# A change to a kernel

A Trainium2 kernel in raw Bass. Each change is traced through the code before it is run; then its result is given, and at the end why.

## The inputs

The reference program's inputs, by name, type and shape:

~~~text
L0_attn_x: float32 [4, 512, 128]
L0_attn_norm_w: float32 [128]
L0_attn_norm_b: float32 [128]
L0_attn_in_proj_w: float32 [772, 128]
L0_attn_conv_w: float32 [512, 4]
L0_attn_conv_b: float32 [512]
L0_attn_dt_bias: float32 [4]
L0_attn_A_log: float32 [4]
L0_attn_D: float32 [4]
L0_attn_rms_w: float32 [256]
L0_attn_out_proj_w: float32 [128, 256]
L0_ffn_gate_w: float32 [8, 128]
L0_ffn_w1: float32 [8, 128, 128]
L0_ffn_b1: float32 [8, 128]
L0_ffn_w2: float32 [8, 128, 128]
L0_ffn_b2: float32 [8, 128]
L0_ffn_w3: float32 [8, 128, 128]
L0_ffn_b3: float32 [8, 128]
L0_ffn_sw1: float32 [256, 128]
L0_ffn_sw2: float32 [256, 128]
L0_ffn_sw3: float32 [128, 256]
L0_c: float32 [4, 128]
L0_wmod: float32 [128, 768]
L1_attn_W_q: float32 [128, 128]
L1_attn_W_k: float32 [128, 128]
L1_attn_W_v: float32 [128, 128]
L1_attn_W_o: float32 [128, 128]
L1_ffn_Wr: float32 [128, 8]
L1_ffn_W1: float32 [8, 128, 512]
L1_ffn_W2: float32 [8, 512, 128]
L1_c: float32 [4, 128]
L1_wmod: float32 [128, 768]
~~~

## The kernel

This version passes the check below. Parts that the changes do not touch are left out, as marked.

~~~python
from contextlib import ExitStack
import concourse.bass as bass
from concourse import mybir
F32 = mybir.dt.float32
BF16 = mybir.dt.bfloat16
ALU = mybir.AluOpType
ACT = mybir.ActivationFunctionType
AX_X = mybir.AxisListType.X
P = 128
B, S, D = 4, 512, 128
TPB = S // P
NT = B * TPB
NTOK = B * S
EPS = 1e-5
DI, HEADS, HP = 256, 4, 64
TAPS = 4
E0, E1 = 8, 8
HID = 512
NH, DK = 16, 8
QG = NH // 4
PIECES = 6
KR = 2 * PIECES * DK
NBLK = NT + E1 - 1
KM = KR + 6
VW = DK + 1
ATT_SCALE = float(DK) ** -0.5
DENSE = B * E0
NEG = -1e30
MOD1_BANK = (5, 6, 7, 1)
Z_BANK = (0, 1, 6, 7)
# ... lines 31 to 43 left out
def offsets(fields):
    out, at = {}, 0
# ... lines 46 to 49 left out
def adaln_kernel(nc, x_in, mixw_in, moe0_in, attn_in, moe1_in, const_in, b3_in, bconst_in, kones_in, out, stop=9):
    with ExitStack() as ctx:
# ... lines 52 to 54 left out
        def sem(name):
            if name not in sems:
                sems[name] = ctx.enter_context(nc.semaphore(name))
            return sems[name]
        ps = ctx.enter_context(nc.psum_tensor("ps", [P, 8, 512], F32))
# ... lines 60 to 72 left out
        ident, identb = w["ident"], w["identb"]
        x = sb("x", [P, NT, D])
        xn = sb("xn", [P, NT, D])
        hT = sb("hT", [P, NTOK])
        siluc = sb("siluc", [P, 8])
        modT = sb("modT", [P, 6, 2, B])
        mod0 = sb("mod0", [P, B, 3 * D])
        mod1 = sb("mod1", [P, B, 4 * D])
# ... lines 81 to 84 left out
        LN = 5
        st = sb("st", [P, LN, NT, 6])
# ... lines 87 to 93 stand in the diff
                self.room, self.size, self.at = room, size, 0
            def take(self, n, dt=F32):
                words = n if dt == F32 else n // 2
                v = self.room[:, self.at:self.at + words]
                self.at += words
                assert self.at <= self.size, self.at
                return v if dt == F32 else v.bitcast(dt)
        ar = Area(arena, ARENA)
# ... lines 102 to 112 left out
            return v.rearrange("p (k h s) -> p k h s", k=2, h=HEADS)
        dtv = ar.take(8 * NT * HEADS).rearrange("p (i t h) -> p i t h", i=8, h=HEADS)
# ... lines 115 to 120 stand in the diff
        X = heads(ar.take(2 * DI))
        Xd = heads(ar.take(2 * DI))
# ... lines 123 to 129 left out
        ar = Area(arena, ARENA)
# ... lines 131 to 134 left out
        later = ar.at
# ... lines 136 to 138 left out
        xm = ar.take(2 * S).rearrange("p (k t) -> p k t", k=2)
        gT = ar.take(4 * S).rearrange("p (k t) -> p k t", k=4)
# ... lines 141 to 155 stand in the diff
        qk = used.take(2 * S).rearrange("p (k t) -> p k t", k=2)
        junk = used.take(2 * S, BF16).rearrange("p (k t) -> p k t", k=2)
# ... lines 158 to 164 left out
        ot = used.take(S)
        rden = ar.take(16).rearrange("p (q j) -> p q j", q=4)
# ... lines 167 to 178 stand in the diff
        nblk = ar.take(4 * E1).rearrange("p (i e) -> p i e", i=4)
        blk = ar.take(NBLK * E1).rearrange("p (j e) -> p j e", e=E1)
        blk1 = ar.take(NBLK).rearrange("p (j e) -> p j e", e=1)
        expert_at = sb("expert_at", [P, NBLK], mybir.dt.int32)
        pos = ar.take(NT).rearrange("p (t e) -> p t e", e=1)
        posu = sb("posu", [P, NT], mybir.dt.uint32)
        slots_x = nc.dram_tensor("slots_x", (NBLK * P, D), F32, kind="Internal").ap()
        slots_y = nc.dram_tensor("slots_y", (NBLK * P, D), F32, kind="Internal").ap()
# ... lines 187 to 199 left out
        for it in range(-2, 17):
# ... lines 201 to 220 left out
        @block.sync
        def _(sp):
# ... lines 223 to 228 stand in the diff
            sp.wait_ge(sem("pool_const"), 3)
            sp.dma_start(slots_x.rearrange("(j p) d -> p j d", p=P), zeros[:, :].unsqueeze(1)
# ... lines 231 to 237 stand in the diff
                for k in range(2):
                    sp.dma_start(kaug[KR:KM, k, :, :], kones_in).then_inc(sem("k_ones"), 16)
                def parts_out(b, a):
                    sp.wait_ge(sem("parts"), 2 * b + a + 1)
                    sp.dma_start(qkd[b, a], pc[:, a]).then_inc(sem(f"parts_out{a}"), 16)
                def relayout(b, a):
                    sp.wait_ge(sem(f"parts_out{a}"), 16 * (b + 1))
                    if b >= 2 and a == 0:
                        sp.wait_ge(sem("pv"), 8 * 4 * (b - 1))
                    for hh in range(2):
                        for c in range(PIECES):
                            rows = slice((hh * PIECES + c) * DK, (hh * PIECES + c + 1) * DK)
# ... lines 250 to 252 left out
                            sp.dma_start(dst, src).then_inc(sem(f"aug{b % 2}"), 16)
# ... lines 254 to 257 left out
                for s in range(NT):
                    sp.wait_ge(sem("mT"), s + 1)
                    b, g = divmod(s, QG)
                    if g == 0 and b >= 2:
                        sp.wait_ge(sem("pv"), 32 * (b - 1))
# ... lines 263 to 283 left out
            for b in range(B):
                sp.wait_ge(sem("x4"), b + 1)
                ts = slice(TPB * b, TPB * (b + 1))
                sp.dma_start(out[:, ts, :], x[:, ts, :]).then_inc(sem("stored"), 16)
            sp.wait_ge(sem("stored"), 16 * B)
        def ln_stats(v, k, src, b):
            for t in range(TPB * b, TPB * (b + 1)):
                v.bn_stats(st[:, k, t, :], src[:, t, :]).then_inc(sem("ln_stats"), 1)
        def ln_moments(v, k, b):
            v.wait_ge(sem("ln_stats"), NT * k + TPB * (b + 1))
            for t in range(TPB * b, TPB * (b + 1)):
                v.bn_aggr(mv[:, k, t, :], st[:, k, t, :]).then_inc(sem("ln_moments"), 1)
        def ln_rstd(pool, k, b):
            ts = slice(TPB * b, TPB * (b + 1))
            pool.wait_ge(sem("ln_moments"), NT * k + TPB * (b + 1))
            if k == 0:
                pool.tensor_scalar(nmean[:, ts], mv[:, k, ts, 0], -1.0, None, ALU.mult)
            pool.tensor_scalar(rs[:, k, ts], mv[:, k, ts, 1], EPS, None, ALU.add).then_inc(sem("ln_var"), 1)
            pool.wait_ge(sem("ln_var"), B * k + b + 1)
            pool.tensor_tensor(rs[:, k, ts], rs[:, k, ts], neghalf[:, ts], ALU.pow).then_inc(sem("ln_rstd"), 1)
        def ln_apply(v, k, src, dst, b):
            v.wait_ge(sem("ln_rstd"), B * k + b + 1)
            for t in range(TPB * b, TPB * (b + 1)):
                v.tensor_scalar(dst[:, t, :], src[:, t, :], mv[:, k, t, 0:1], rs[:, k, t:t + 1],
                                ALU.subtract, ALU.mult).then_inc(sem("ln_out"), 1)
        @block.gpsimd
        def _(pool):
# ... lines 311 to 313 left out
            pool.wait_ge(sem("pool_const"), 2)
            for b in range(B):
# ... lines 316 to 321 stand in the diff
            for i in range(NT + 3):
                if i < NT:
# ... lines 324 to 327 left out
                    x3 = xs[:, t, :].rearrange("p (h e) -> p h e", h=HEADS)
                    pool.wait_ge(sem("xs_tok"), 3 * (t // TPB + 1))
                    pool.tensor_tensor(X[:, k], x3, dtv[:, 7, t, :].unsqueeze(2).to_broadcast([P, HEADS, HP]),
                                       ALU.mult).then_inc(sem("X"), 1)
                    pool.tensor_tensor(Dx[:, k], x3, w["D"].unsqueeze(2).to_broadcast([P, HEADS, HP]),
                                       ALU.mult).then_inc(sem("Dx"), 1)
# ... lines 334 to 339 left out
                if 0 <= i - 2 < NT:
                    t = i - 2
                    pool.wait_ge(sem("ssq"), t + 1)
                    pool.tensor_scalar(rr[:, t:t + 1], ssq[:, t:t + 1], 1.0 / DI, EPS, ALU.mult,
                                       ALU.add).then_inc(sem("msq"), 1)
                    pool.wait_ge(sem("msq"), t + 1)
                    pool.tensor_tensor(rr[:, t:t + 1], rr[:, t:t + 1], neghalf[:, 0:1], ALU.pow)\
                        .then_inc(sem("rms"), 1)
                if 0 <= i - 3:
# ... lines 349 to 375 stand in the diff
                pool.wait_ge(sem("pr"), i + 1)
                if e == 0:
                    pool.tensor_copy(yacc[:, ts], pr[:, i % 2, :]).then_inc(sem("yacc"), 1)
                else:
                    pool.wait_ge(sem("yacc"), i)
                    pool.tensor_tensor(yacc[:, ts], yacc[:, ts], pr[:, i % 2, :], ALU.add).then_inc(sem("yacc"), 1)
            if stop == 2:
# ... lines 383 to 396 stand in the diff
                    if i >= 2:
                        pool.wait_ge(sem("parts"), i - 1)
                    pool.tensor_tensor(qk[:, a, :], ropet[:, 2 * a, :], ropet[:, 2 * a + 1, :], ALU.add)\
                        .then_inc(sem("qk"), 1)
                for i in (2 * b, 2 * b + 1):
                    a = i % 2
                    pool.wait_ge(sem("part_hi"), i + 1)
                    pool.tensor_tensor(qk[:, a, :], qk[:, a, :], pc[:, a, 0, :], ALU.subtract).then_inc(sem("res"), 1)
                for i in (2 * b, 2 * b + 1):
                    a = i % 2
                    pool.wait_ge(sem("part_mid"), i + 1)
# ... lines 408 to 414 stand in the diff
                pool.wait_ge(sem("slots_clear"), 16)
                for t in range(NT):
                    pool.indirect_dma_start(out=slots_x[:, :], out_offset=bass.IndirectOffsetOnAxis(
                        ap=posu[:, t:t + 1], axis=0), in_=xn[:, t, :], in_offset=None).then_inc(sem("scattered"), 16)
                pool.wait_ge(sem("ys_out"), 16 * len(BLOCK_GROUPS))
                for t in range(NT):
                    pool.indirect_dma_start(out=yt[:, t, :], out_offset=None, in_=slots_y[:, :],
                                            in_offset=bass.IndirectOffsetOnAxis(ap=posu[:, t:t + 1], axis=0))\
                        .then_inc(sem(f"gathered{t // TPB}"), 16)
        @block.scalar
        def _(act):
            act.wait_ge(sem("ld_mixw"), 16)
            act.activation(siluc[:, :], w["cT"], ACT.Silu).then_inc(sem("siluc"), 1)
            for b in range(B):
                act.wait_ge(sem("ln_rstd"), b + 1)
# ... lines 430 to 436 left out
            for b in range(B):
                act.wait_ge(sem("mod0_ps"), b + 1)
                act.activation(mod0[:, b, :], ps[:, 1 + b, 0:384], ACT.Identity).then_inc(sem("mod0"), 1)
            for b in range(B):
                act.wait_ge(sem("mod1_ps"), b + 1)
                act.activation(mod1[:, b, :], ps[:, MOD1_BANK[b], :], ACT.Identity).then_inc(sem("mod0"), 1)
            for b in range(B):
                act.wait_ge(sem("xnT_ps"), b + 1)
                act.activation(hT[:, b * S:(b + 1) * S], ps[:, 6 + b % 2, :], ACT.Identity,
                               scale=w["norm_w"], bias=w["norm_b"]).then_inc(sem("hT"), 1)
            def to_tokens(b):
                for c in range(3):
# ... lines 449 to 451 left out
                    ts = slice(TPB * b, TPB * (b + 1))
                    dst = xs[:, ts, c * P:(c + 1) * P] if c < 2 else Bt[:, ts, :]
                    act.activation(dst, src, ACT.Identity).then_inc(sem("xs_tok"), 1)
            for b in range(B):
                for c in range(4):
# ... lines 457 to 459 left out
                    act.activation(acc[:, c, :], ps[:, c, :], ACT.Identity, scale=w["conv_w"][:, 4 * c + 3:4 * c + 4],
                                   bias=w["conv_b"][:, c:c + 1]).then_inc(sem("conv_last_tap"), 1)
# ... lines 462 to 479 left out
            def decays(t):
                k = t % 2
                if t >= 2:
                    act.wait_ge(sem("seg_ps"), t - 1)
                for hh in range(HEADS):
                    act.activation(ua[:, k, hh, :], w["tri"], ACT.Identity, scale=av[:, t, hh:hh + 1])\
                        .then_inc(sem("ua"), 1)
            decays(0)
            for i in range(NT + 2):
                if i < NT:
                    t, k = i, i % 2
                    if t + 1 < NT:
# ... lines 492 to 497 left out
                if 0 <= i - 2:
# ... lines 499 to 502 left out
                    act.activation(yT[:, k].rearrange("p a s -> p (a s)"), ps[:, 6, k * 256:(k + 1) * 256],
                                   ACT.Identity).then_inc(sem("yT"), 1)
                    if t >= 1:
                        act.wait_ge(sem("ssq"), t)
                    act.activation(ysq[:, :], y[:, k, :], ACT.Square, accum_out=ssq[:, t:t + 1])\
# ... lines 508 to 517 stand in the diff
            act.wait_ge(sem("gate_shifted"), 1)
            act.activation(rt[:, 1], rt[:, 0], ACT.Exp).then_inc(sem("gate_exp"), 1)
            for i in range(32):
                n, e = divmod(i, E0)
                act.wait_ge(sem("p1_ps"), i + 1)
                if i >= 2:
                    act.wait_ge(sem("p2_ps"), i - 1)
                act.activation(gT[:, i % 2, :], ps[:, 2 + i % 2, :], ACT.Silu, bias=w["b1"][:, e:e + 1])\
# ... lines 526 to 529 left out
                act.activation(s3[:, i % 2, :], ps[:, 4 + i % 2, :], ACT.Identity).then_inc(sem("s3"), 1)
            for j in range(8):
                act.wait_ge(sem("sa_ps"), j + 1)
                if j >= 2:
                    act.wait_ge(sem("sg"), j - 1)
                else:
                    act.wait_ge(sem("p2_ps"), 31 + j)
# ... lines 537 to 543 stand in the diff
                    act.wait_ge(sem(f"parts_out{a}"), 16 * b)
                act.activation(pc[:, a, 0, :], qk[:, a, :], ACT.Identity).then_inc(sem("part_hi"), 1)
            def part_mid(b, a):
                act.wait_ge(sem("res"), 2 * b + a + 1)
                act.activation(pc[:, a, 1, :], qk[:, a, :], ACT.Identity).then_inc(sem("part_mid"), 1)
            def probs(u):
# ... lines 550 to 555 left out
                act.activation(pt[:, u % 3, :, 0:n], ps[:, 4 + 2 * k:6 + 2 * k, 0:n], ACT.Exp,
                               scale=ATT_SCALE).then_inc(sem("probs"), 1)
# ... lines 558 to 562 left out
            for it in range(-2, 17):
                for i in range(8):
                    if 0 <= it < 16:
                        probs(8 * it + i)
                    if i == 1 and it >= 1:
                        s = it - 1
                        act.wait_ge(sem("pv"), 8 * (s + 1))
                        if s >= 1:
                            act.wait_ge(sem("at"), s)
                        act.activation(ot[:, :], ps[:, 3, :], ACT.Identity).then_inc(sem("ot"), 1)
# ... lines 573 to 579 left out
                    if i == 5 and it >= 4 and it % 4 == 0:
                        k = ring_read(act, "aT", it // 4 - 1)
                        act.activation(aT[:, :], ps[:, k, :], ACT.Identity).then_inc(sem("aT"), 1)
# ... lines 583 to 588 left out
            for b in range(B):
                act.wait_ge(sem("xnT_ps"), B * 3 + b + 1)
                act.activation(hT[:, b * S:(b + 1) * S], ps[:, 6 + b % 2, :], ACT.Identity).then_inc(sem("hT"), 1)
            act.wait_ge(sem("top_diff"), 1)
            act.activation(rt[:, 10, :, 0], rt[:, 9, :, 0], ACT.Exp).then_inc(sem("top_exp"), 1)
# ... lines 594 to 600 stand in the diff
            v.wait_ge(sem("ld_x"), 16)
            for b in range(B + 1):
                if b < B:
                    ln_stats(v, 0, x, b)
                if b >= 1:
                    ln_moments(v, 0, b - 1)
            v.wait_ge(sem("modT_ps"), 1)
            n = [0]
            def step(ins):
                n[0] += 1
                ins.then_inc(sem("mod_step"), 1)
                v.wait_ge(sem("mod_step"), n[0])
# ... lines 613 to 618 left out
            v.tensor_scalar(g, g, 2.0, None, ALU.mult).then_inc(sem("modT"), 1)
            v.tensor_scalar(modT[:, 1:5:3], modT[:, 1:5:3], 1.0, None, ALU.add).then_inc(sem("modT"), 1)
            for i in range(B + 3):
                if i < B:
                    b, ts = i, slice(TPB * i, TPB * (i + 1))
                    v.wait_ge(sem("h_normed"), TPB * (b + 1))
                    v.wait_ge(sem("mod0"), b + 1)
                    v.tensor_tensor(h[:, ts, :], h[:, ts, :], mod0[:, b, D:2 * D].unsqueeze(1)
                                    .to_broadcast([P, TPB, D]), ALU.mult).then_inc(sem("h_scaled"), 1)
                if 0 <= i - 1 < B:
                    b, ts = i - 1, slice(TPB * (i - 1), TPB * i)
# ... lines 630 to 701 left out
            for i in range(NT + 3):
# ... lines 703 to 738 left out
                if 0 <= t < NT:
# ... lines 740 to 746 left out
                    v.tensor_tensor(y3, yd, Dx[:, k], ALU.add).then_inc(sem("y_a"), 1)
                    if c > 0:
                        v.tensor_tensor(Yo[:, :, :], yo, bc(eact[:, 0, t, :]), ALU.mult).then_inc(sem("y_b"), 1)
                if u >= 0:
                    v.wait_ge(sem("o_ps"), u + 1)
                    v.wait_ge(sem("rms"), u + 1)
                    if u >= 2:
                        v.wait_ge(sem("x1"), u - 1)
                    v.scalar_tensor_tensor(out=o[:, l, :], in0=ps[:, 7, P * (1 + l):P * (2 + l)],
                                           scalar=rr[:, u:u + 1], in1=h[:, u, :], op0=ALU.mult,
                                           op1=ALU.add).then_inc(sem("o_sum"), 1)
                if 0 <= t < NT:
                    v.wait_ge(sem("y_a"), t + 1)
                    if c > 0:
                        v.wait_ge(sem("y_b"), 2 * (3 * b + c - 1) + 1)
                        v.tensor_tensor(y3, y3, Yo[:, :, :], ALU.add).then_inc(sem("y_b"), 1)
# ... lines 763 to 766 left out
                if 0 <= t < NT:
                    if c > 0:
# ... lines 769 to 782 stand in the diff
            def rstep(ins):
                nr[0] += 1
                ins.then_inc(sem("route"), 1)
                v.wait_ge(sem("route"), nr[0])
            def bc8(a):
                return a.to_broadcast([P, NT, 8])
            iota = w["iota"].unsqueeze(1).to_broadcast([P, NT, 8])
            def first_of_largest(src, top, hot, tmp, tmp1):
# ... lines 791 to 798 left out
            v.tensor_tensor(q[0], logits, bc8(one[2]), ALU.subtract).then_inc(sem("gate_shifted"), 1)
# ... lines 800 to 828 left out
            def product(i):
                e = i % E0
                v.wait_ge(sem("p2_ps"), i + 1)
                v.wait_ge(sem("s3"), i + 1)
                if i >= 2:
                    v.wait_ge(sem("yacc"), i - 1)
                v.scalar_tensor_tensor(out=pr[:, i % 2, :], in0=ps[:, 6 + i % 2, :], scalar=w["b2"][:, e:e + 1],
                                       in1=s3[:, i % 2, :], op0=ALU.add, op1=ALU.mult).then_inc(sem("pr"), 1)
            masked(0, "wbc_ps", ("p3_ps", 1), 0, "xm")
            for i in range(32):
                if i + 1 < 32:
                    masked(i + 1, "wbc_ps", ("p3_ps", 1), 0, "xm")
                if i >= 1:
# ... lines 842 to 874 stand in the diff
                    v.wait_ge(sem("qk"), 2 * (b - 1) + j // 2 + 1)
                v.tensor_tensor(ropet[:, j, :], ps[:, k, :], w[("cos", "sin")[j % 2]], ALU.mult)\
# ... lines 877 to 884 left out
            def maximum(s, i):
# ... lines 886 to 892 left out
                v.tensor_tensor_reduce(out=junk[:, i % 2, 0:n], in0=ps[:, k, 0:n], in1=w["mask"][:, (3 - qt) * P:4 * P],
                                       scale=1.0, scalar=3 * NEG, op0=ALU.add, op1=ALU.max,
                                       accum_out=mx[:, s % 2, qt, j:j + 1]).then_inc(sem("mx"), 1)
            def max_parts(s, step):
# ... lines 897 to 899 left out
                else:
                    v.wait_ge(sem("m_parts"), 4 * s + step)
                if step == 0:
                    ins = v.tensor_scalar(mpc[:, k, :, :, 0], mx[:, k], -1.0, None, ALU.mult)
                elif step == 1:
                    ins = v.scalar_tensor_tensor(out=mres[:, :, :], in0=mx[:, k], scalar=-1.0, in1=mpc[:, k, :, :, 0],
                                                 op0=ALU.mult, op1=ALU.subtract)
                elif step == 2:
                    ins = v.tensor_copy(mpc[:, k, :, :, 1], mres[:, :, :])
                else:
                    ins = v.tensor_tensor(mpc[:, k, :, :, 2], mres[:, :, :], mpc[:, k, :, :, 1], ALU.subtract)
                ins.then_inc(sem("m_parts"), 1)
            def o_norm(s):
# ... lines 913 to 916 left out
                    v.wait_ge(sem("at"), s)
# ... lines 918 to 921 left out
                v.tensor_tensor(at[:, :, 4 * g:4 * g + 4, :], o4[:, :, :, 0:DK],
                                rden[:, :, :].unsqueeze(3).to_broadcast([P, 4, 4, DK]), ALU.mult).then_inc(sem("at"), 1)
            def attn_out(b):
                k = ring_read(v, "ao", b)
                tt = slice(TPB * b, TPB * (b + 1))
                v.tensor_tensor(ao[:, :].rearrange("p (t d) -> p t d", t=TPB),
                                ps[:, k, :].rearrange("p (t d) -> p t d", t=TPB),
                                mod1[:, b, 0:D].unsqueeze(1).to_broadcast([P, TPB, D]), ALU.mult).then_inc(sem("ao"), 1)
                v.wait_ge(sem("ao"), b + 1)
                v.tensor_tensor(x[:, tt, :], x[:, tt, :], ao[:, :].rearrange("p (t d) -> p t d", t=TPB), ALU.add)\
                    .then_inc(sem("x3"), 1)
# ... lines 933 to 936 left out
            for it in range(-2, 17):
                for i in range(8):
# ... lines 939 to 949 left out
                        attn_out(it // 4 - 1)
                    if it in (2, 6) and i % 2 == 0:
# ... lines 952 to 975 stand in the diff
            v.wait_ge(sem("rank_ps"), 1)
            d = [dp[:, i] for i in range(6)]
            flat = [dp[:, i].rearrange("p e t -> p (e t)") for i in range(6)]
            rank = ps[:, 7, 0:NT * E1].rearrange("p (e t) -> p e t", e=E1)
            rstep(v.tensor_copy(flat[0], ps[:, 7, NT * E1:2 * NT * E1]))
            rstep(v.tensor_tensor_scan(flat[1], w["segment"], flat[0], 0.0, ALU.mult, ALU.add))
            rstep(v.tensor_tensor(d[2], d[1][:, :, NT - 1:NT].to_broadcast([P, E1, NT]),
                                  w["full"].unsqueeze(1).to_broadcast([P, E1, NT]), ALU.is_gt))
# ... lines 984 to 992 left out
            v.tensor_scalar(posu[:, :], pos[:, :, 0], -1.0, None, ALU.add).then_inc(sem("posu"), 1)
            rstep(v.tensor_tensor(blk[:, :, :], nblk[:, 1, :].unsqueeze(1).to_broadcast([P, NBLK, E1]),
                                  w["block"].unsqueeze(2).to_broadcast([P, NBLK, E1]), ALU.is_le))
            rstep(v.tensor_reduce(blk1, blk[:, :, :], AX_X, ALU.add))
            v.tensor_scalar(expert_at[:, :], blk1[:, :, 0], float(E1 - 1), float(HID), ALU.min, ALU.mult)\
                .then_inc(sem("expert_at"), 1)
            rstep(v.scalar_tensor_tensor(out=q[6], in0=q[5], scalar=NEG, in1=q[4], op0=ALU.mult, op1=ALU.add))
            rstep(v.tensor_reduce(one[8], q[6], AX_X, ALU.max))
            v.tensor_tensor(rt[:, 9, :, 0], rt[:, 8, :, 0], rt[:, 2, :, 0], ALU.subtract).then_inc(sem("top_diff"), 1)
# ... lines 1002 to 1008 stand in the diff
                    if j >= 2:
                        v.wait_ge(sem("p1_ps"), DENSE + j - 1)
# ... lines 1011 to 1022 stand in the diff
            for b in range(B):
                ts = slice(TPB * b, TPB * (b + 1))
                v.wait_ge(sem(f"gathered{b}"), 16 * TPB)
                for t in range(TPB * b, TPB * (b + 1)):
                    v.scalar_tensor_tensor(out=yt[:, t, :], in0=yt[:, t, :], scalar=wtop[:, t:t + 1],
                                           in1=mod1[:, b, 3 * D:4 * D], op0=ALU.mult, op1=ALU.mult)\
                        .then_inc(sem("y_weighted"), 1)
                v.wait_ge(sem("y_weighted"), TPB * (b + 1))
                v.tensor_tensor(x[:, ts, :], x[:, ts, :], yt[:, ts, :], ALU.add).then_inc(sem("x4"), 1)
        @block.tensor
        def _(pe):
# ... lines 1034 to 1041 left out
            pe.wait_ge(sem("modT"), 2)
            for b in range(B):
                for n, c in enumerate((0, 1, 2)):
                    mm = pe.matmul(ps[:, 1 + b, n * D:(n + 1) * D], modT[:, c, 0, b:b + 1].to_broadcast([P, P]), ident,
                                   start=True, stop=True)
                mm.then_inc(sem("mod0_ps"), 1)
            for b in range(B):
                if b == 3:
                    pe.wait_ge(sem("mod0"), 1)
                for n, c in enumerate((2, 3, 4, 5)):
# ... lines 1052 to 1063 stand in the diff
                transposes(1, b)
            def to_tokens(b):
                for c in range(3):
# ... lines 1067 to 1070 left out
                    elif m == 1:
# ... lines 1072 to 1076 left out
            for b in range(B):
                pe.wait_ge(sem("hT"), b + 1)
# ... lines 1079 to 1091 left out
                if b == 0:
                    pe.wait_ge(sem("hT"), B)
# ... lines 1094 to 1173 left out
                    pe.wait_ge(sem("hT"), B * (k - 1) + b + 1)
# ... lines 1175 to 1188 left out
            pe.wait_ge(sem("x1"), NT)
# ... lines 1190 to 1193 left out
            pe.wait_ge(sem("b3_step"), 8)
# ... lines 1195 to 1202 left out
            def expert_in(i):
                n, e = divmod(i, E0)
                pe.wait_ge(sem("xm"), i + 1)
# ... lines 1206 to 1208 left out
                pe.matmul(ps[:, 2 + i % 2, :], w["w1"][:, e * D:(e + 1) * D], xm[:, i % 2, :], start=True,
                          stop=True).then_inc(sem("p1_ps"), 1)
# ... lines 1211 to 1213 left out
            def expert_out(i):
# ... lines 1215 to 1218 left out
                pe.matmul(ps[:, 6 + i % 2, :], w["w2"][:, e * D:(e + 1) * D], gT[:, i % 2, :], start=True,
                          stop=True).then_inc(sem("p2_ps"), 1)
# ... lines 1221 to 1232 left out
            def shared_out(j):
                n, i = divmod(j, 2)
                pe.wait_ge(sem("sg"), j + 1)
                if j == 0:
# ... lines 1237 to 1269 stand in the diff
                n = ring_at[item]
                if n >= RING:
# ... lines 1272 to 1274 left out
            def project(b, j):
                k = ring_bank("rope", b, j)
                pe.matmul(ps[:, k, :], w[("wq", "wqs", "wk", "wks")[j]], hT[:, b * S:(b + 1) * S], start=True,
# ... lines 1278 to 1285 left out
            def scores(s, i):
# ... lines 1287 to 1293 left out
                pe.matmul(ps[:, k, 0:n], qaug[0:KR, b % 2, 2 * g + j // 2, qt * P:(qt + 1) * P],
                          kaug[0:KR, b % 2, 4 * g + j, 0:n], start=True, stop=True).then_inc(sem("ring_ps"), 1)
# ... lines 1296 to 1302 left out
            def scores_T(u):
# ... lines 1304 to 1311 left out
                for hh in range(2):
                    bank = 4 + 2 * (u % 2) + hh
# ... lines 1314 to 1339 left out
                pe.wait_ge(sem("at"), 4 * (b + 1))
# ... lines 1341 to 1381 left out
            for b in range(B):
                pe.wait_ge(sem("h4"), b + 1)
# ... lines 1384 to 1386 left out
            hot = rt[:, 5].rearrange("p t e -> p e t")
            pe.matmul(ps[:, 7, 0:NT * E1], w["tri"], hot, start=True, stop=True)
# ... lines 1389 to 1395 stand in the diff
                        if js.start == j:
                            pe.wait_ge(sem(f"ld_blocks{c}"), 16)
                    if j >= 2:
                        pe.wait_ge(sem("xT"), j - 1)
                    pe.transpose(ps[:, 2 + j % 2, 0:P], xb[:, j, :], ident).then_inc(sem("xT_ps"), 1)
                if 0 <= i < NBLK:
                    j = i
                    at_w[j] = pe.value_load(expert_at[0:1, j:j + 1], min_val=0, max_val=(E1 - 1) * HID)
# ... lines 1404 to 1428 stand in the diff
    import numpy as np
    k = np.arange(P)
# ... lines 1431 to 1462 left out
def lay_out(i):
    import numpy as np
    a = {k: np.asarray(v) for k, v in i.items()}
    def rows(v):
# ... lines 1467 to 1520 left out
~~~

## The check

Each version is built for the chip and then run in the instruction-level simulator with its race detector on. The run must end, and the outputs must be finite and agree with the reference within bounds. A version can fail by a data race, a semaphore race, a deadlock, NaN or inf, wrong values, a read of memory that it has not written, or a refusal by the build. The simulator fills memory that was never written with NaN and refuses most reads of bytes that still belong to an earlier tile. The race detector takes semaphore waits and drains, with what follows from them, as order. Queue order serves between TensorE's matmuls and transposes, except in the row-tile case below; on another engine it does not order a compute instruction's write after an earlier compute instruction's read, whatever the distance. It also counts as data races, when nothing orders them, two engines on one PSUM bank and 32-partition quadrant, reads included; two matmuls from different row tiles of one tiling mode into one bank and quadrant; and two Pool instructions in which different Q7 cores both read or both write the same 16 partitions, the cores being counted from each operand's start partition. A wait on an engine's compute instruction covers its earlier compute instructions. Most reads of SBUF or PSUM bytes last written under another tensor's name are refused, padding included.

## Change 1, to the kernel above

~~~diff
--- before.py
+++ after.py
@@ -87,7 +87,8 @@
         mv = sb("mv", [P, LN, NT, 2])
         rs = sb("rs", [P, LN, NT])
         nmean = sb("nmean", [P, NT])
-        ARENA = 30720
+        ARENA = 30728
+        KAUG = ARENA - NH * S
         arena = sb("arena", [P, ARENA])
         class Area:
             def __init__(self, room, size):
@@ -115,6 +116,9 @@
         av = ar.take(NT * HEADS).rearrange("p (t h) -> p t h", h=HEADS)
         eact = ar.take(2 * NT * HEADS).rearrange("p (i t h) -> p i t h", i=2, h=HEADS)
         ua = heads(ar.take(2 * HEADS * P))
+        b3f = arena[:, ar.at - 1024:ar.at]
+        b3r = arena[:, ar.at:ar.at + 1024]
+        b3c = arena[:, ar.at + 1024:ar.at + 1024 + 1536].bitcast(BF16).rearrange("p (i c) -> p i c", i=3)
         L = heads(ar.take(2 * HEADS * P))
         M = heads(ar.take(2 * HEADS * P))
         Gm = ar.take(2 * P).rearrange("p (k s) -> p k s", k=2)
@@ -141,15 +145,12 @@
         s3 = ar.take(2 * S).rearrange("p (k t) -> p k t", k=2)
         pr = ar.take(2 * S).rearrange("p (k t) -> p k t", k=2)
         yacc = ar.take(NTOK)
-        b3f = ar.take(1024)
-        b3r = ar.take(1024)
-        b3c = ar.take(3 * 1024, BF16).rearrange("p (i c) -> p i c", i=3)
+        assert ar.at <= KAUG
         b3p = sb("b3p", [P, E0, D], BF16)
-        top = ar.at
         wtop = sb("wtop", [P, NT])
         ar.at = later
         qaug = ar.take(2 * 8 * S, BF16).rearrange("p (k a t) -> p k a t", k=2, a=8)
-        kaug = ar.take(2 * NH * S, BF16).rearrange("p (k a t) -> p k a t", k=2, a=NH)
+        kaug = arena[:, KAUG:ARENA].bitcast(BF16).rearrange("p (k a t) -> p k a t", k=2, a=NH)
         va = ar.take(2 * TPB * NH * 32).rearrange("p (k t h d) -> p k t h d", k=2, t=TPB, h=NH)
         used = Area(packed["moe0"], offsets(PACKS["moe0"])[1])
         ropet = used.take(4 * S).rearrange("p (k t) -> p k t", k=4)
@@ -167,12 +168,12 @@
         at = ar.take(TPB * D).rearrange("p (q h d) -> p q h d", q=TPB, h=NH)
         aT = used.take(S)
         ao = used.take(S)
+        assert ar.at <= KAUG
         ar.at = later
         ar.take(12 * NT * 8)
         xb = ar.take(NBLK * D).rearrange("p (j d) -> p j d", d=D)
         xT = ar.take(2 * P).rearrange("p (k s) -> p k s", k=2)
         gs = ar.take(2 * HID).rearrange("p (k h) -> p k h", k=2)
-        gsT = ar.take(2 * HID).rearrange("p (k h) -> p k h", k=2)
         ys = ar.take(NBLK * D).rearrange("p (j d) -> p j d", d=D)
         yt = ar.take(NT * D).rearrange("p (t d) -> p t d", d=D)
         dp = ar.take(6 * NT * E1).rearrange("p (i e t) -> p i e t", i=6, e=E1)
@@ -223,6 +224,7 @@
             sp.dma_start(x[:, :, :], x_in).then_inc(sem("ld_x"), 16)
             sp.dma_start(packed["mixw"][:, :], mixw_in).then_inc(sem("ld_mixw"), 16)
             sp.dma_start(packed["const"][:, :], const_in).then_inc(sem("ld_const"), 16)
+            sp.dma_start(b3f[:, :], b3_in.rearrange("p e d -> p (e d)")).then_inc(sem("ld_b3"), 16)
             sp.dma_start(bconst[:, :], bconst_in).then_inc(sem("ld_bconst"), 16)
             sp.dma_start(packed["moe0"][:, :], moe0_in).then_inc(sem("ld_moe0"), 16)
             sp.dma_start(packed["attn"][:, :], attn_in).then_inc(sem("ld_attn"), 16)
@@ -231,7 +233,6 @@
                          .to_broadcast([P, NBLK, D])).then_inc(sem("slots_clear"), 16)
             if stop >= 2:
                 sp.wait_ge(sem("x1"), NT)
-                sp.dma_start(b3f[:, :], b3_in.rearrange("p e d -> p (e d)")).then_inc(sem("ld_b3"), 16)
                 sp.dma_start(packed["moe1"][:, :], moe1_in).then_inc(sem("ld_moe1"), 16)
             if stop >= 3:
                 sp.wait_ge(sem("kaug_clear"), 1)
@@ -316,6 +317,20 @@
                 ln_rstd(pool, 0, b)
             for b in range(B):
                 ln_rstd(pool, 1, b)
+            pool.wait_ge(sem("ld_b3"), 16)
+            m = [0]
+            def step(ins):
+                m[0] += 1
+                ins.then_inc(sem("b3_step"), 1)
+                pool.wait_ge(sem("b3_step"), m[0])
+            step(pool.memset(b3p[:, :, :], 0.0))
+            step(pool.tensor_copy(b3c[:, 0], b3f[:, :]))
+            step(pool.tensor_tensor(b3r[:, :], b3f[:, :], b3c[:, 0], ALU.subtract))
+            step(pool.tensor_copy(b3c[:, 1], b3r[:, :]))
+            step(pool.tensor_tensor(b3c[:, 2], b3r[:, :], b3c[:, 1], ALU.subtract))
+            for i in range(3):
+                rows = slice(32 * (i + 1), 32 * (i + 2))
+                step(pool.tensor_copy(b3p[rows].rearrange("p e d -> p (e d)"), b3c[rows, i]))
             pool.wait_ge(sem("ld_const"), 16)
             pool.wait_ge(sem("ld_mixw"), 16)
             pool.wait_ge(sem("decay_in"), 1)
@@ -349,27 +364,15 @@
                     t = i - 3
                     pool.wait_ge(sem("o_gated"), t + 1)
                     pool.tensor_tensor(x[:, t, :], x[:, t, :], o[:, t % 2, :], ALU.add).then_inc(sem("x1"), 1)
+                if i >= 9 and i % TPB == 1:
+                    ln_rstd(pool, 2, i // TPB - 2)
             if stop == 1:
                 pool.wait_ge(sem("x1"), NT)
                 pool.nop().then_inc(sem("x_final"), NT)
                 return
-            for b in range(B):
-                ln_rstd(pool, 2, b)
-            pool.wait_ge(sem("ld_b3"), 16)
+            ln_rstd(pool, 2, B - 1)
             pool.memset(wp[:, :, :], 0.0).then_inc(sem("wp_clear"), 1)
-            m = [0]
-            def step(ins):
-                m[0] += 1
-                ins.then_inc(sem("b3_step"), 1)
-                pool.wait_ge(sem("b3_step"), m[0])
-            step(pool.memset(b3p[:, :, :], 0.0))
-            step(pool.tensor_copy(b3c[:, 0], b3f[:, :]))
-            step(pool.tensor_tensor(b3r[:, :], b3f[:, :], b3c[:, 0], ALU.subtract))
-            step(pool.tensor_copy(b3c[:, 1], b3r[:, :]))
-            step(pool.tensor_tensor(b3c[:, 2], b3r[:, :], b3c[:, 1], ALU.subtract))
-            for i in range(3):
-                rows = slice(32 * (i + 1), 32 * (i + 2))
-                step(pool.tensor_copy(b3p[rows].rearrange("p e d -> p (e d)"), b3c[rows, i]))
+            pool.memset(kaug[:, :, :, :], 0.0).then_inc(sem("kaug_clear"), 1)
             for i in range(32):
                 n, e = divmod(i, E0)
                 ts = slice(n * S, (n + 1) * S)
@@ -383,14 +386,15 @@
                 pool.wait_ge(sem("x2"), B)
                 pool.nop().then_inc(sem("x_final"), B)
                 return
+            for b in range(B):
+                ln_rstd(pool, 3, b)
             pool.wait_ge(sem("x2"), B)
-            pool.memset(kaug[:, :, :, :], 0.0).then_inc(sem("kaug_clear"), 1)
             pool.memset(va[:, :, :, :, :], 0.0).then_inc(sem("va_clear"), 1)
             pool.wait_ge(sem("va_clear"), 1)
             pool.memset(va[:, :, :, :, DK:DK + 1], 1.0).then_inc(sem("va_clear"), 1)
             for b in range(B):
-                ln_rstd(pool, 3, b)
-            for b in range(B):
+                if b == 3:
+                    ln_rstd(pool, 4, 0)
                 for i in (2 * b, 2 * b + 1):
                     a = i % 2
                     pool.wait_ge(sem("rope"), 2 * (i + 1))
@@ -408,7 +412,7 @@
                     pool.tensor_tensor(pc[:, a, 2, :], qk[:, a, :], pc[:, a, 1, :], ALU.subtract)\
                         .then_inc(sem("parts"), 1)
             if stop > 3:
-                for b in range(B):
+                for b in range(1, B):
                     ln_rstd(pool, 4, b)
                 pool.wait_ge(sem("posu"), 1)
                 pool.wait_ge(sem("h4"), B)
@@ -508,10 +512,10 @@
                         .then_inc(sem("ssq"), 1)
             if stop == 1:
                 return
-            def hT_evac(k, layer, scale, bias):
+            def hT_evac(k, layer, scale, bias, bank=6):
                 for b in range(B):
                     act.wait_ge(sem("xnT_ps"), B * (k - 1) + b + 1)
-                    act.activation(hT[:, b * S:(b + 1) * S], ps[:, 6 + b % 2, :], ACT.Identity,
+                    act.activation(hT[:, b * S:(b + 1) * S], ps[:, bank + b % 2, :], ACT.Identity,
                                    scale=modT[:, scale, layer, b:b + 1], bias=modT[:, bias, layer, b:b + 1])\
                         .then_inc(sem("hT"), 1)
             hT_evac(2, 0, 4, 3)
@@ -537,7 +541,7 @@
                 act.activation(gT[:, j % 2, :], ps[:, 2 + j % 2, :], ACT.Silu).then_inc(sem("sh"), 1)
             if stop == 2:
                 return
-            hT_evac(3, 1, 1, 0)
+            hT_evac(3, 1, 1, 0, bank=2)
             def part_hi(b, a):
                 act.wait_ge(sem("qk"), 2 * b + a + 1)
                 if b >= 1:
@@ -594,7 +598,7 @@
             for j in range(NBLK):
                 act.wait_ge(sem("p1_ps"), DENSE + j + 1)
                 if j >= 2:
-                    act.wait_ge(sem("gsT_ps"), j - 1)
+                    act.wait_ge(sem("p2_ps"), DENSE + j - 1)
                 act.activation(gs[:, j % 2, :], ps[:, j % 2, :], ACT.Gelu).then_inc(sem("h1"), 1)
         @block.vector
         def _(v):
@@ -769,14 +773,21 @@
                         v.wait_ge(sem("y_b"), 2 * (3 * b + c - 1) + 2)
                     v.wait_ge(sem("sz"), 2 * (b + 1))
                     v.tensor_tensor(y[:, k, :], y[:, k, :], sz[:, t, :], ALU.mult).then_inc(sem("y_gated"), 1)
+                if i >= 8:
+                    b = i // TPB - 2
+                    if i % TPB == 0:
+                        v.wait_ge(sem("x1"), TPB * (b + 1))
+                        ln_stats(v, 2, x, b)
+                    elif i % TPB == 1:
+                        ln_moments(v, 2, b)
+                    elif i % TPB == 2:
+                        ln_apply(v, 2, x, xn, b)
             if stop == 1:
                 return
-            for b in range(B):
-                v.wait_ge(sem("x1"), TPB * (b + 1))
-                ln_stats(v, 2, x, b)
-                ln_moments(v, 2, b)
-            for b in range(B):
-                ln_apply(v, 2, x, xn, b)
+            v.wait_ge(sem("x1"), NT)
+            ln_stats(v, 2, x, B - 1)
+            ln_moments(v, 2, B - 1)
+            ln_apply(v, 2, x, xn, B - 1)
             q = [rt[:, i] for i in range(12)]
             one = [rt[:, i, :, 0:1] for i in range(12)]
             nr = [0]
@@ -842,33 +853,56 @@
                     product(i - 1)
             product(31)
             v.wait_ge(sem("p3_ps"), 32)
-            for j in range(8):
-                v.wait_ge(sem("sh"), j + 1)
-                v.wait_ge(sem("sb_ps"), j + 1)
-                if j >= 2:
-                    v.wait_ge(sem("z_acc"), j - 1)
-                v.tensor_tensor(xm[:, j % 2, :], ps[:, 4 + j % 2, :], gT[:, j % 2, :], ALU.mult).then_inc(sem("sg"), 1)
-            for n in range(B):
-                ts = slice(n * S, (n + 1) * S)
-                v.wait_ge(sem("z_acc"), 2 * (n + 1))
-                v.wait_ge(sem("yacc"), 8 * (n + 1))
-                v.tensor_tensor(yacc[:, ts], yacc[:, ts], ps[:, Z_BANK[n], :], ALU.add).then_inc(sem("y0_sum"), 1)
-                v.wait_ge(sem("y0_sum"), n + 1)
-                v.tensor_scalar(yacc[:, ts], yacc[:, ts], modT[:, 5, 0, n:n + 1], None, ALU.mult)\
-                    .then_inc(sem("y0"), 1)
-            for n in range(B):
-                tt = slice(TPB * n, TPB * (n + 1))
-                v.wait_ge(sem("y0T_ps"), n + 1)
-                v.tensor_tensor(x[:, tt, :], x[:, tt, :], ps[:, 4 + n % 2, :].rearrange("p (t d) -> p t d", t=TPB),
-                                ALU.add).then_inc(sem("x2"), 1)
+            for j in range(14):
+                if j < 8:
+                    v.wait_ge(sem("sh"), j + 1)
+                    v.wait_ge(sem("sb_ps"), j + 1)
+                    if j >= 2:
+                        v.wait_ge(sem("z_acc"), j - 1)
+                    v.tensor_tensor(xm[:, j % 2, :], ps[:, 4 + j % 2, :], gT[:, j % 2, :], ALU.mult)\
+                        .then_inc(sem("sg"), 1)
+                if j % 2 == 1 and 0 <= (j - 3) // 2 < B:
+                    n = (j - 3) // 2
+                    ts = slice(n * S, (n + 1) * S)
+                    v.wait_ge(sem("z_acc"), 2 * (n + 1))
+                    v.wait_ge(sem("yacc"), 8 * (n + 1))
+                    v.tensor_tensor(yacc[:, ts], yacc[:, ts], ps[:, Z_BANK[n], :], ALU.add).then_inc(sem("y0_sum"), 1)
+                    v.wait_ge(sem("y0_sum"), n + 1)
+                    v.tensor_scalar(yacc[:, ts], yacc[:, ts], modT[:, 5, 0, n:n + 1], None, ALU.mult)\
+                        .then_inc(sem("y0"), 1)
+                if j % 2 == 1 and 0 <= (j - 5) // 2 < B:
+                    n = (j - 5) // 2
+                    tt = slice(TPB * n, TPB * (n + 1))
+                    v.wait_ge(sem("y0T_ps"), n + 1)
+                    v.tensor_tensor(x[:, tt, :], x[:, tt, :], ps[:, Z_BANK[n], :].rearrange("p (t d) -> p t d", t=TPB),
+                                    ALU.add).then_inc(sem("x2"), 1)
+                    if stop > 2:
+                        v.wait_ge(sem("x2"), n + 1)
+                        ln_stats(v, 3, x, n)
+                        ln_moments(v, 3, n)
+                if j % 2 == 1 and 0 <= (j - 7) // 2 < B and stop > 2:
+                    ln_apply(v, 3, x, xn, (j - 7) // 2)
             if stop == 2:
                 return
-            for b in range(B):
-                v.wait_ge(sem("x2"), b + 1)
-                ln_stats(v, 3, x, b)
-                ln_moments(v, 3, b)
-            for b in range(B):
-                ln_apply(v, 3, x, xn, b)
+            def router_input(b, step):
+                ts = slice(TPB * b, TPB * (b + 1))
+                if step == 0:
+                    v.wait_ge(sem("x3"), b + 1)
+                    ln_stats(v, 4, x, b)
+                elif step == 1:
+                    ln_moments(v, 4, b)
+                elif step == 2:
+                    ln_apply(v, 4, x, xn, b)
+                elif step == 3:
+                    v.wait_ge(sem("ln_out"), NT * 3 + TPB * (b + 1))
+                    v.tensor_tensor(xn[:, ts, :], xn[:, ts, :],
+                                    mod1[:, b, 2 * D:3 * D].unsqueeze(1).to_broadcast([P, TPB, D]), ALU.mult)\
+                        .then_inc(sem("h4_scaled"), 1)
+                else:
+                    v.wait_ge(sem("h4_scaled"), b + 1)
+                    v.tensor_tensor(xn[:, ts, :], xn[:, ts, :],
+                                    mod1[:, b, D:2 * D].unsqueeze(1).to_broadcast([P, TPB, D]), ALU.add)\
+                        .then_inc(sem("h4"), 1)
             def rope(b, j):
                 k = ring_read(v, "rope", b, j)
                 if b >= 1:
@@ -952,24 +986,14 @@
                         rope((it + 6) // 4, i // 2)
                     if it in (4, 8) and i == 6:
                         values((it + 4) // 4)
+                    if it >= 5 and it % 4 == 1 and 2 <= i < 7 and stop > 3:
+                        router_input(it // 4 - 1, i - 2)
             if stop == 3:
                 v.wait_ge(sem("x3"), B)
                 v.nop().then_inc(sem("x_final"), B)
                 return
-            for b in range(B):
-                v.wait_ge(sem("x3"), b + 1)
-                ln_stats(v, 4, x, b)
-                ln_moments(v, 4, b)
-            for b in range(B):
-                ln_apply(v, 4, x, xn, b)
-                ts = slice(TPB * b, TPB * (b + 1))
-                for i, op in ((2, ALU.mult), (1, ALU.add)):
-                    v.wait_ge(sem("ln_out"), NT * 3 + TPB * (b + 1))
-                    if i == 1:
-                        v.wait_ge(sem("h4_scaled"), b + 1)
-                    v.tensor_tensor(xn[:, ts, :], xn[:, ts, :],
-                                    mod1[:, b, i * D:(i + 1) * D].unsqueeze(1).to_broadcast([P, TPB, D]), op)\
-                        .then_inc(sem("h4_scaled" if i == 2 else "h4"), 1)
+            for step in range(5):
+                router_input(B - 1, step)
             v.wait_ge(sem("gate1_ps"), 1)
             q[4] = logits
             first_of_largest(q[4], one[2], q[5], q[7], one[3])
@@ -1002,7 +1026,7 @@
             v.wait_ge(sem("top_exp"), 1)
             rstep(v.tensor_scalar(rt[:, 11, :, 0], rt[:, 10, :, 0], 1.0, None, ALU.add))
             v.reciprocal(wtop[:, :], rt[:, 11, :, 0]).then_inc(sem("wtop"), 1)
-            for i in range(-1, NBLK + 2):
+            for i in range(-1, NBLK + 1):
                 if 0 <= i + 1 < NBLK:
                     j = i + 1
                     v.wait_ge(sem("xT_ps"), j + 1)
@@ -1011,12 +1035,6 @@
                     v.tensor_copy(xT[:, j % 2, :], ps[:, 2 + j % 2, 0:P]).then_inc(sem("xT"), 1)
                 if 0 <= i - 1 < NBLK:
                     j = i - 1
-                    v.wait_ge(sem("gsT_ps"), j + 1)
-                    if j >= 2:
-                        v.wait_ge(sem("p2_ps"), DENSE + j - 1)
-                    v.tensor_copy(gsT[:, j % 2, :], ps[:, 4 + j % 2, :]).then_inc(sem("gsT"), 1)
-                if 0 <= i - 2 < NBLK:
-                    j = i - 2
                     v.wait_ge(sem("p2_ps"), DENSE + j + 1)
                     v.tensor_copy(ys[:, j, :], ps[:, 6 + j % 2, 0:D]).then_inc(sem("pr"), 1)
             v.wait_ge(sem("wtop"), 1)
@@ -1052,12 +1070,12 @@
                     mm = pe.matmul(ps[:, MOD1_BANK[b], n * D:(n + 1) * D], modT[:, c, 1, b:b + 1].to_broadcast([P, P]),
                                    ident, start=True, stop=True)
                 mm.then_inc(sem("mod1_ps"), 1)
-            def transposes(k, b):
+            def transposes(k, b, bank=6):
                 pe.wait_ge(sem("ln_out"), NT * (k - 1) + TPB * (b + 1))
                 if b >= 2:
                     pe.wait_ge(sem("hT"), B * (k - 1) + b - 1)
                 for i in range(TPB):
-                    mm = pe.transpose(ps[:, 6 + b % 2, i * P:(i + 1) * P], xn[:, TPB * b + i, :], ident)
+                    mm = pe.transpose(ps[:, bank + b % 2, i * P:(i + 1) * P], xn[:, TPB * b + i, :], ident)
                 mm.then_inc(sem("xnT_ps"), 1)
             pe.wait_ge(sem("mod0"), 2 * B)
             for b in range(B):
@@ -1237,33 +1255,33 @@
                     pe.wait_ge(sem("pr"), 32)
                 pe.matmul(ps[:, Z_BANK[n], :], w["sw3"][:, i * D:(i + 1) * D],
                           xm[:, j % 2, :], start=(i == 0), stop=(i == 1)).then_inc(sem("z_acc"), 1)
-            for j in range(8):
-                n, i = divmod(j, 2)
-                ts = slice(n * S, (n + 1) * S)
-                if j >= 2:
-                    pe.wait_ge(sem("sh"), j - 1)
-                    pe.wait_ge(sem("sg"), j - 1)
-                pe.matmul(ps[:, 2 + j % 2, :], w["sw1"][:, i * P:(i + 1) * P], hT[:, ts], start=True,
-                          stop=True).then_inc(sem("sa_ps"), 1)
-                pe.matmul(ps[:, 4 + j % 2, :], w["sw2"][:, i * P:(i + 1) * P], hT[:, ts], start=True,
-                          stop=True).then_inc(sem("sb_ps"), 1)
-                if j >= 1:
+            for j in range(15):
+                if j < 8:
+                    n, i = divmod(j, 2)
+                    ts = slice(n * S, (n + 1) * S)
+                    if j >= 2:
+                        pe.wait_ge(sem("sh"), j - 1)
+                        pe.wait_ge(sem("sg"), j - 1)
+                    pe.matmul(ps[:, 2 + j % 2, :], w["sw1"][:, i * P:(i + 1) * P], hT[:, ts], start=True,
+                              stop=True).then_inc(sem("sa_ps"), 1)
+                    pe.matmul(ps[:, 4 + j % 2, :], w["sw2"][:, i * P:(i + 1) * P], hT[:, ts], start=True,
+                              stop=True).then_inc(sem("sb_ps"), 1)
+                if 1 <= j <= 8:
                     shared_out(j - 1)
-            shared_out(7)
-            for n in range(B):
-                pe.wait_ge(sem("y0"), n + 1)
-                if n >= 2:
-                    pe.wait_ge(sem("x2"), n - 1)
-                for i in range(TPB):
-                    mm = pe.transpose(ps[:, 4 + n % 2, i * P:(i + 1) * P], yacc[:, n * S + i * P:n * S + (i + 1) * P],
-                                      ident)
-                mm.then_inc(sem("y0T_ps"), 1)
+                if j % 2 == 0 and 0 <= j // 2 - 2 < B:
+                    n = j // 2 - 2
+                    pe.wait_ge(sem("y0"), n + 1)
+                    for i in range(TPB):
+                        mm = pe.transpose(ps[:, Z_BANK[n], i * P:(i + 1) * P],
+                                          yacc[:, n * S + i * P:n * S + (i + 1) * P], ident)
+                    mm.then_inc(sem("y0T_ps"), 1)
+                if j % 2 == 0 and j >= 8 and stop > 2:
+                    if j == 8:
+                        pe.wait_ge(sem("sh"), 8)
+                    transposes(3, j // 2 - 4, bank=2)
             if stop == 2:
                 return
             pe.wait_ge(sem("ld_attn"), 16)
-            pe.wait_ge(sem("y0"), B)
-            for b in range(B):
-                transposes(3, b)
             pe.wait_ge(sem("hT"), B * 3)
             pe.wait_ge(sem("x2"), B)
             def ring_bank(*item):
@@ -1389,7 +1407,7 @@
             pe.matmul(ps[:, 7, NT * E1:2 * NT * E1], ones[:, :], hot, start=True, stop=True).then_inc(sem("rank_ps"), 1)
             pe.wait_ge(sem("expert_at"), 1)
             at_w = {}
-            for i in range(-1, NBLK + 2):
+            for i in range(-1, NBLK + 1):
                 if 0 <= i + 1 < NBLK:
                     j = i + 1
                     for c, js in enumerate(BLOCK_GROUPS):
@@ -1404,25 +1422,19 @@
                     pe.wait_ge(sem("xT"), j + 1)
                     if j >= 2:
                         pe.wait_ge(sem("h1"), DENSE + j - 1)
-                    pe.matmul(ps[:, j % 2, :], xT[:, j % 2, :], w["W1"][:, bass.ds(at_w[j], HID)], start=True,
-                              stop=True).then_inc(sem("p1_ps"), 1)
+                    for q in range(4):
+                        mm = pe.matmul(ps[:, j % 2, q * P:(q + 1) * P], w["W1"][:, bass.ds(at_w[j] + q * P, P)],
+                                       xT[:, j % 2, :], start=True, stop=True)
+                    mm.then_inc(sem("p1_ps"), 1)
                 if 0 <= i - 1 < NBLK:
                     j = i - 1
                     pe.wait_ge(sem("h1"), DENSE + j + 1)
-                    if j >= 2:
-                        pe.wait_ge(sem("gsT"), j - 1)
-                    for q in range(4):
-                        mm = pe.transpose(ps[:, 4 + j % 2, q * P:(q + 1) * P], gs[:, j % 2, q * P:(q + 1) * P], ident)
-                    mm.then_inc(sem("gsT_ps"), 1)
-                if 0 <= i - 2 < NBLK:
-                    j = i - 2
-                    pe.wait_ge(sem("gsT"), j + 1)
                     if j >= 2:
                         pe.wait_ge(sem("pr"), DENSE + j - 1)
                     elif j == 0:
                         pe.wait_ge(sem("posu"), 1)
                     for q in range(4):
-                        mm = pe.matmul(ps[:, 6 + j % 2, 0:D], gsT[:, j % 2, q * P:(q + 1) * P],
+                        mm = pe.matmul(ps[:, 6 + j % 2, 0:D], gs[:, j % 2, q * P:(q + 1) * P],
                                        w["W2"][:, bass.ds(at_w[j] + q * D, D)], start=(q == 0), stop=(q == 3))
                     mm.then_inc(sem("p2_ps"), 1)
 def shape_constants():
~~~

### Trace

1. Hunks in diff order.
   - `ARENA` grows by 8 words, and `KAUG = 30728 - 8192 = 22536`.
   - `b3f`, `b3r` and `b3c` move onto `ua`, `L`, `M`, `Gm` and 256 words beyond. `kaug` is pinned at the arena's end, with two asserts. `gsT` is dropped.
   - The `ld_b3` DMA moves to the start, and Pool's eight b3 steps move before `decay_in`.
   - Layer-2 norm goes inside the Mamba loops, and the `kaug` memset moves before the dense experts.
   - Layer-3 `ln_rstd` goes before the `x2` wait, and layer 4 is split.
   - `hT_evac(3)` and `transposes(3)` use banks 2 and 3. The shared expert, y0, x2 and layer 3 are interleaved, with y0T in `Z_BANK`.
   - `router_input` enters the attention loop.
   - The sparse experts compute the hidden layer transposed, without `gsT`.

2. Sizes. `kaug` holds 2*16*512 = 16384 bf16, or 8192 words, exactly `arena[:, 22536:30728]`. `ua`, `L` and `M` are 1024 words each; `Gm` is 256. `b3c` has 1536 words, or 3072 bf16 = 3*1024. The arena grows by 32 bytes per partition. Both asserts depend partly on omitted allocations; the printed ones give no excess.

3. Is b3 prepared correctly at its new place? Pool waits `ld_b3` 16. Steps: memset, copy, subtract, copy, subtract, three row copies = 8, each waited, matching PE's `b3_step` 8. The DMA writes `b3f` before the first read. `b3p` has its own storage.

4. Can `ua` or `M` be overwritten while b3 is being prepared? ACT writes `ua` in `decays(0)` from `av`. Pool finishes all eight steps before `pool.wait_ge(sem("decay_in"), 1)` and its work after it. The deciding waits of ACT and VectorE on that work are in omitted lines. `X` is written by Pool itself after self-waited steps. No printed line shows a race; this remains the main uncertainty.

5. Layer 2 in the loops, i = 0..18. Vector does stats at 8, 12, 16, moments at 9, 13, 17 and apply at 10, 14, 18 for b = 0, 1, 2. Pool does rstd at 9, 13, 17.
   - Vector i=8 needs `x1` 4, given at Pool i=6; i=16 needs 12, given at Pool i=14.
   - Pool i=9 needs `ln_moments` 36, given by vector i=9; vector i=10 needs `ln_rstd` 9, which Pool gives at the end of i=9.
   - Batch 3 follows both loops: vector waits `x1` 16, then Pool rstd gives 12. The counts close without a cycle.

6. Does the early `kaug` memset hit live Mamba data? Pool's last `ln_rstd` waits `ln_moments` 48, which vector reaches only after `x1` 16 and its whole loop. That also covers Pool's last read of `o`. `assert ar.at <= KAUG` keeps `yacc` and the other dense buffers below it. `kones` waits `kaug_clear`.

7. Shared-expert interleave.
   - Vector j=3: sg(3), then y0(0), needing `z_acc` 2 from PE j=2.
   - PE j=4: shared_out(3), then y0T(0), needing y0 1.
   - Vector j=5: y0(1), needing `z_acc` 4 from PE j=4; x2(0), stats and moments.
   - PE j=6: y0T(1), needing y0 2.
   - Vector j=7: sg(7) uses PE j=7's matmul; y0(2) needs `z_acc` 6 from PE j=6; x2(1); apply(0) needs `ln_rstd` 13.
   - PE j=8: shared_out(7), y0T(2), then `transposes(3,0)`, needing `ln_out` 36 from vector j=7.
   - Vector j=9: y0(3) needs `z_acc` 8, issued by PE j=8 before any wait on j=9.
   - PE j=10: y0T(3). Vector j=11: x2(3) and apply(2). Vector j=13: apply(3). PE j=14 transposes it.
   All 14 vector and 15 PE trips close.

8. Pool for layer 3: `ln_rstd(3,b)` stands before `x2` 4. With the old order, vector could not reach all of x2 without a cycle (PE j=8 needs apply(0)); as placed, rstd(3,0) needs only moments from vector j=5.

9. PSUM in that phase.
   - y0T(n) overwrites `Z_BANK[n]`, whose vector reader is covered by `y0` n+1. Later z accumulations use other banks, so no start flag clears an open group.
   - Banks 2 and 3: PE waits `sh` 8 before transposing; b=2 waits `hT` 9, b=3 waits 10.
   - ACT overwrites `hT` after `xnT_ps`, whose transposes follow every sa/sb matmul. The Trainium skill's tensor page says matmuls complete in program order.
   - The attention ring begins after `hT` 12 and `x2` 4.

10. `router_input` at it = 5, 9, 13 serves b = 0, 1, 2. Pool's `ln_rstd(4,0)` sits before its b=3 work. Does it hang? Rope b=3 is at it=6, later than vector's moments at it=5 i=3. Pool therefore waits only for it=5, and vector's i=4 apply needs only Pool's b=2 work. Rope b=2 came at it=2; ACT's placement of part b=2 is omitted. For b=1, moments come at it=9, after rope b=3. b=3 runs after the loop. Step 3 waits `ln_out` 52 for b=0; step 4 waits `h4_scaled` 1. `xn`'s earlier PE reads precede the `hT` evacuations that feed attention.

11. Sparse algebra. The new first product is W1-chunk.T @ xT: [128 hidden, 128 tokens] per q, four slices filling one bank of 512 fp32. Each slice is one matmul with start, so cleared bits lose nothing. Gelu is elementwise. The second product gs[q].T @ W2[q] gives [tokens, D], accumulated over four. The largest offset is 3584 + 384 + 128 = 4096. W1 becomes a register-addressed stationary operand of partition start 0; no stated rule forbids it.

12. Sparse waits. ACT writes `gs[j%2]` after `p2_ps` 32+j-1, the read of j-2. PE writes bank j%2 after `h1` 32+j-1, and `6+j%2` after `pr` 32+j-1. `xT` reuse waits `p1_ps`. p2(0) follows `xT` 1 through p1 and h1, so earlier vector routing reads are covered, even without `gsT`. At i=23 both loops finish j=22; `pr` reaches 55.

13. Shifted `ys`, `yt` and `dp` overlay attention buffers. `dp` is written after `rank_ps`, and `ys` after p2, both downstream of attention; `yt` waits `ys_out`.

14. No printed fault is found. The riskiest new access is b3's early use of `ua`, `L`, `M` and `Gm`. Pool's in-order self-waited `b3_step` sequence before `decay_in` closes it as far as the dependent work waits on Pool; those waits are partly omitted. The forecast is a pass.

Verdict before the run: it passes the check (chance of passing: 77 in 100).

### Result

The version was refused by the build.

~~~text
AssertionError: a register-held lhsT / LDWEIGHTS address is not supported with float32 operands
  line 1530, in kernel: adaln_kernel(nc, out=out, **args)
  line 1050, in adaln_kernel: @block.tensor
  line 1426, in _: mm = pe.matmul(ps[:, j % 2, q * P:(q + 1) * P], w["W1"][:, bass.ds(at_w[j] + q * P, P)],
~~~

## Trying a fix

The build refuses `pe.matmul` in the sparse loop: a stationary operand in float32 may not have a register-held address. The change swapped the operands, so `w["W1"][:, bass.ds(at_w[j] + q * P, P)]` became lhsT; before, that slice was the moving operand and `xT` the stationary one. Step 11 allowed this wrongly. W2 is still moving, and its lhsT `gs` has a fixed address, so only this matmul has the slip. A repair can put the chosen 512 columns of W1 at a fixed address before each block's four matmuls. VectorE can copy them beside `xT`: its `p1_ps` wait already frees both buffers, and the `xT` count covers the earlier copy. The 1024 words of the dropped `gsT` hold two such blocks. Restoring the transposes would undo the sparse change.

~~~diff
--- before.py
+++ after.py
@@ -175,4 +175,5 @@
         xT = ar.take(2 * P).rearrange("p (k s) -> p k s", k=2)
         gs = ar.take(2 * HID).rearrange("p (k h) -> p k h", k=2)
+        w1_block = ar.take(2 * HID).rearrange("p (k h) -> p k h", k=2)
         ys = ar.take(NBLK * D).rearrange("p (j d) -> p j d", d=D)
         yt = ar.take(NT * D).rearrange("p (t d) -> p t d", d=D)
@@ -1027,4 +1028,6 @@
             rstep(v.tensor_scalar(rt[:, 11, :, 0], rt[:, 10, :, 0], 1.0, None, ALU.add))
             v.reciprocal(wtop[:, :], rt[:, 11, :, 0]).then_inc(sem("wtop"), 1)
+            v.wait_ge(sem("expert_at"), 1)
+            v.wait_ge(sem("ld_moe1"), 16)
             for i in range(-1, NBLK + 1):
                 if 0 <= i + 1 < NBLK:
@@ -1033,4 +1036,6 @@
                     if j >= 2:
                         v.wait_ge(sem("p1_ps"), DENSE + j - 1)
+                    w1_at = v.value_load(expert_at[0:1, j:j + 1], min_val=0, max_val=(E1 - 1) * HID)
+                    v.tensor_copy(w1_block[:, j % 2, :], w["W1"][:, bass.ds(w1_at, HID)])
                     v.tensor_copy(xT[:, j % 2, :], ps[:, 2 + j % 2, 0:P]).then_inc(sem("xT"), 1)
                 if 0 <= i - 1 < NBLK:
@@ -1424,5 +1429,5 @@
                         pe.wait_ge(sem("h1"), DENSE + j - 1)
                     for q in range(4):
-                        mm = pe.matmul(ps[:, j % 2, q * P:(q + 1) * P], w["W1"][:, bass.ds(at_w[j] + q * P, P)],
+                        mm = pe.matmul(ps[:, j % 2, q * P:(q + 1) * P], w1_block[:, j % 2, q * P:(q + 1) * P],
                                        xT[:, j % 2, :], start=True, stop=True)
                     mm.then_inc(sem("p1_ps"), 1)
~~~

Every stationary operand in the printed sparse loop now has a fixed address. Block j's copy waits for block j-2's matmuls, and PE's wait for `xT` j+1 covers both copies. The space returns to the old total, which fitted. The new risks are VectorE's `value_load` and register-held read, and W1 likely lying in the `moe1` pack. Races elsewhere that the refusal hid weigh more, since the early b3 work depends partly on left-out waits. Chance of passing: 72 in 100.

The patched version failed with a data race.

~~~text
RaceCondition: Single-core race (core 0)
WRITE(arena) without proper synchronization with prior op READ(arena) which is Pool instruction #31, but this WRITE is only synchronized with Pool instructions through #28.
Prior Instruction I-307 :  PL TensorTensor wait:S[b3_step]>=2 out=[dt.float32@arena_set+24256:[[30728, 128], [1, 1024]]] in=[dt.float32@arena_set+23232:[[30728, 128], [1, 1024]], dt.bfloat16@arena_set+50560:[[61456, 128], [1, 1024]]] op=AluOpType.subtract  update:S[b3_step]++1
Current Instruction I-1054 : ACT Activation out=[dt.float32@arena_set+23232:[[30728, 128], [1, 128]]] in=[dt.float32@const_set+128:[[2095, 128], [1, 128]], 0, dt.float32@arena_set+23040:[[30728, 128], [1, 1]], 0] func=ActivationFunctionType.Identity  update:S[ua]++1
~~~

### A second try, on top of the first

The stationary-operand refusal is gone; a race that it hid now shows. The prior read is Pool's third b3 step, the subtract that reads `b3f` at arena offset 23232; the later write is ACT's first `ua` activation in `decays(0)`, at that offset. ACT is ordered only through Pool #28, while the subtract is #31. The change laid `b3f` over `ua` and moved these steps here, but gave ACT no wait on them; Pool's place before `decay_in` does not order ACT. `b3r` and `b3c` lie likewise over `L`, `M` and `Gm`, whose writers stand in left-out lines. So a wait just before `decays(0)` might leave `Gm` open. ACT waiting for `b3_step` 8 before the conv evacuations covers all that follows from `conv_last_tap`. X's writer is Pool itself, already ordered.

~~~diff
--- before.py
+++ after.py
@@ -458,4 +458,5 @@
                     dst = xs[:, ts, c * P:(c + 1) * P] if c < 2 else Bt[:, ts, :]
                     act.activation(dst, src, ACT.Identity).then_inc(sem("xs_tok"), 1)
+            act.wait_ge(sem("b3_step"), 8)
             for b in range(B):
                 for c in range(4):
~~~

ACT now follows all eight b3 steps before it writes `ua`, and the engines that take its conv outputs inherit that order. No cycle appears: ACT's fourth `hT` evacuation already needs layer 1's last `ln_rstd`, after which Pool needs only `ld_b3`. What remains is a fault still hidden further on, in the interleaved norms, in the attention loop's left-out lines or in the first run of the W1 copy. Chance of passing: 72 in 100.

The patched version passed the check.

The run confirms that the refusal and the race are gone; the patched version was not run on a chip. Both repairs cure their faults for the check. The `b3_step` wait adds more order than the message needs: it stands before the conv evacuations, not just before `decays(0)`, so those too must now follow Pool's b3 steps. That early place rests on a guess at the left-out writers of `L`, `M` and `Gm`.

## Why change 1 failed

The first rule comes from the message: this builder takes no register-held lhsT address with float32 operands. Before the change, `xT` was the static lhsT and the W1 slice was rhs. The second fault follows the check's rule that only waits, drains and what follows from them order engines. Before the change, `b3f`, `b3r` and `b3c` were taken from a second `Area` that starts again at word 0 of the same `arena`, so separate `ar.take` calls do not show that they lay off `ua`. The printed order made them safe: SP's DMA into `b3f` waited for `x1` at `NT`, and Pool's b3 steps waited for `ld_b3`. The change put the DMA and the steps ahead of the Mamba loops, on the words of `ua`, without a wait on ACT's side.

On a chip. The build refuses this version, so no program exists and nothing reaches a chip.

The trace in hindsight. Step 11 noticed the exact change, "W1 becomes a register-addressed stationary operand of partition start 0", and closed it with "no stated rule forbids it". It assumed that an address form accepted for rhs is also accepted for lhsT in float32. The printed code showed the contrast: `xT` was the static lhsT in the old call, `gs` is static in the second product, and register slices of W1 and W2 stood only as rhs. That contrast called for a check of its own.

Step 14 then named the b3 overlay as the riskiest access and left this operand out of the ranking. On the overlay, steps 4 and 14 saw the danger but let it rest on left-out waits. `b3f` covers exactly the words of `ua`, and no printed wait holds ACT's writes in `decays(0)` behind Pool's b3 steps. Pool's order before its own `decay_in` wait binds Pool alone. Once the build went through, the first run showed that race, and the patched version closes it with a wait on ACT's side. The `b3_step` count of eight and the 4096-column bound hold, but neither bears on operand legality or on ACT's order.

To carry over. When a change swaps a matmul's operands, check address form and dtype for each role: a register-held slice accepted as float32 rhs is refused by this builder as float32 lhsT. When it lays one buffer over another, find the wait that holds the engine that writes next, its own or one passed on through another engine; the first user's own waits do not hold a different engine.
